# A change to a kernel

A Trainium2 kernel in raw Bass. Each change is traced through the code before it is run; then its result is given, and at the end why.

## The inputs

The reference program's inputs, by name, type and shape:

~~~text
x: float32 [8, 256, 128]
ctx_1024: float32 [8, 256, 128]
L0_attn_W_qkv: float32 [384, 128]
L0_attn_b_qkv: float32 [384]
L0_attn_W_out: float32 [128, 128]
L0_attn_b_out: float32 [128]
L0_xattn_Wq: float32 [128, 128]
L0_xattn_bq: float32 [128]
L0_xattn_Wk: float32 [128, 128]
L0_xattn_bk: float32 [128]
L0_xattn_Wv: float32 [128, 128]
L0_xattn_bv: float32 [128]
L0_ffn_scores: float32 [512, 8]
L0_ffn_expert_weights: float32 [512, 2]
L0_ffn_top_experts: int32 [512, 2]
L0_ffn_w1: float32 [128, 1024]
L0_ffn_w2: float32 [1024, 128]
L1_attn_W_qkv: float32 [384, 128]
L1_attn_b_qkv: float32 [384]
L1_xattn_Wq: float32 [128, 128]
L1_xattn_bq: float32 [128]
L1_xattn_Wk: float32 [128, 128]
L1_xattn_bk: float32 [128]
L1_xattn_Wv: float32 [128, 128]
L1_xattn_bv: float32 [128]
L1_xattn_Wo: float32 [128, 128]
L1_xattn_bo: float32 [128]
L1_ffn_routing_token: float32 [128]
L1_ffn_gamma_l: float32 [128]
L1_ffn_w1_l: float32 [64, 128]
L1_ffn_b1_l: float32 [64]
L1_ffn_w2_l: float32 [128, 64]
L1_ffn_b2_l: float32 [128]
L1_ffn_gamma_h: float32 [128]
L1_ffn_w1_h: float32 [512, 128]
L1_ffn_b1_h: float32 [512]
L1_ffn_w2_h: float32 [128, 512]
L1_ffn_b2_h: float32 [128]
~~~

## The kernel

This version passes the check below. Parts that the changes do not touch are left out, as marked.

~~~python
import concourse.bass as bass
from concourse import mybir
from contextlib import ExitStack
import numpy as np
fp32 = mybir.dt.float32
bf16 = mybir.dt.bfloat16
int32 = mybir.dt.int32
ALU = mybir.AluOpType
ACT = mybir.ActivationFunctionType
AX = mybir.AxisListType
B, S, D = 8, 256, 128
# ... lines 12 to 17 stand in the diff
L = 4
FT = 4
NF = 8
NC = 5
KEFF = 144.0
TOPK = 128
NEVER = -3e38
TOP_HALVES_AHEAD = (3, 1)
# ... lines 26 to 29 left out
LN2 = float(np.log(2.0))
# ... lines 31 to 34 left out
AHEAD_C = 3
SELF = (0, 2)
def build(nc, t):
    ctx = ExitStack()
    with ctx:
        def sb(name, shape, dt=fp32):
            return ctx.enter_context(nc.sbuf_tensor(name + "_sb", shape, dt))
        def ps(name, shape, dt=fp32):
            return ctx.enter_context(nc.psum_tensor(name, shape, dt))
        def sem(name):
            return ctx.enter_context(nc.semaphore(name))
        x_all = sb("x_all", [P, B * NT, D])
        ctxT = sb("ctxT", [P, B * S])
# ... lines 48 to 54 stand in the diff
        stats = sb("stats", [P, 2, NT, 6])
        mv = sb("mv", [P, 2, NT, 2])
        rstd = sb("rstd", [P, 2, NT])
        xn = sb("xn", [P, 2, NT, D])
        xnT = sb("xnT", [P, 2, S])
# ... lines 60 to 66 stand in the diff
        probT = sb("probT", [P, 8, NT, S])
        uT = sb("uT", [P, 2, NG, S])
        den_inv = sb("den_inv", [P, NT, H])
        o_tok = sb("o_tok", [P, 2, NT, D])
        oT = sb("oT", [P, 2, S])
        k_ctx = sb("k_ctx", [P, B * S])
        v_ctx = sb("v_ctx", [P, B, NT, D])
# ... lines 74 to 96 left out
        z_rstd = sb("z_rstd", [P, B, NT])
        s_junk = sb("s_junk", [P, D])
        rnorm = sb("rnorm", [P, B, NT])
        xr = sb("xr", [P, 2, NT, D])
        xrT = sb("xrT", [P, B * S])
        d_w1 = sb("d_w1", [P, NC, P])
        d_b1 = sb("d_b1", [P, NC])
# ... lines 104 to 113 stand in the diff
        s_row = row()
        shifted = row()
        e_row = row()
        k_inv = sb("k_inv", [B, S])
        min_junk = row()
        level = sb("level", [B, 2])
        exponent = sb("exponent", [B, 1], int32)
# ... lines 121 to 123 left out
        at_one = row()
        n_at_one = sb("n_at_one", [B, 1])
        place = row()
        highest = row()
        inv_level = sb("inv_level", [B, 1])
        score = row()
        work = [row(), row()]
# ... lines 131 to 148 stand in the diff
            sem("stats_ready"), sem("mv_ready"), sem("rstd_step"), sem("rstd_ready"), sem("xn_ready"))
# ... lines 150 to 156 stand in the diff
        s2_psum, exp_ready, pv_psum, uT_ready = sem("s2_psum"), sem("exp_ready"), sem("pv_psum"), sem("uT_ready")
        u_psum, inv_ready, o_ready = sem("u_psum"), sem("inv_ready"), sem("o_ready")
        oT_psum, oT_ready, y_psum = sem("oT_psum"), sem("oT_ready"), sem("y_psum")
        biased, x_ready = sem("biased"), sem("x_ready")
        causal_step = sem("causal_step")
        sc_psum, mask_step, negmax1_ready, bias_ready, prob_ready = (
            sem("sc_psum"), sem("mask_step"), sem("negmax1_ready"), sem("bias_ready"), sem("prob_ready"))
        probT_psum, probT_ready, o1_psum, inv1_ready, x_mid = (
            sem("probT_psum"), sem("probT_ready"), sem("o1_psum"), sem("inv1_ready"), sem("x_mid"))
        f_in, f_stats_ready, f_mv_ready, f_rstd_ready, f_xn_ready = (
            sem("f_in"), sem("f_stats_ready"), sem("f_mv_ready"), sem("f_rstd_ready"), sem("f_xn_ready"))
        f_xnT_psum, f_xnT_ready, f_h_psum, f_h_ready, f_y_psum, f_wsum_ready, f_x = (
            sem("f_xnT_psum"), sem("f_xnT_ready"), sem("f_h_psum"), sem("f_h_ready"), sem("f_y_psum"), sem("f_wsum_ready"), sem("f_x"))
        d_in, d_folded, s_tok_ready, z_stats_ready, z_mv_ready, z_ready, rn_step, rn_ready = (
            sem("d_in"), sem("d_folded"), sem("s_tok_ready"), sem("z_stats_ready"), sem("z_mv_ready"), sem("z_ready"), sem("rn_step"), sem("rn_ready"))
        xr_ready, xrT_psum, xrT_ready, light_bias = sem("xr_ready"), sem("xrT_psum"), sem("xrT_ready"), sem("light_bias")
        d_h_psum, d_h_ready, d_y_psum, light_done, heavy_copied, heavy_ready = (
            sem("d_h_psum"), sem("d_h_ready"), sem("d_y_psum"), sem("light_done"), sem("heavy_copied"), sem("heavy_ready"))
        shift_step, top_step, pick_step, score_step = sem("shift_step"), sem("top_step"), sem("pick_step"), sem("score_step")
        s_row_psum, s_row_ready, chain, shifted_ready, e_ready = (
            sem("s_row_psum"), sem("s_row_ready"), sem("chain"), sem("shifted_ready"), sem("e_ready"))
        weight_ready, w_psum, w_ready, x_final = (
            sem("weight_ready"), sem("w_psum"), sem("w_ready"), sem("x_final"))
        out_done = [sem(f"out_done{i}") for i in range(4)]
        block = ctx.enter_context(nc.Block())
        MANY = (0, B)
        def has(n, lo):
            return lo <= n < lo + B
        def prepared(i, lo):
            if lo == 0 and i + 3 < B + AHEAD:
                return i + 3
            if lo == B and lo + AHEAD_C <= i + 3 < lo + B:
                return item(i + 3)
            return None
        def v_count(n):
            return n + 1 if n < B else max(B, n + 1 - B)
        def in_middle(n):
            return B + AHEAD <= n < 3 * B + AHEAD_C
# ... lines 195 to 202 left out
            return m if m < B else m + 2 * B
        def batch(n):
            return n % B if n < 2 * B else (n + FT // NT) % B
        def tiles(n):
            return slice(NT * batch(n), NT * batch(n) + NT)
        def last_tiles(b):
            return tiles(3 * B + b)
# ... lines 210 to 215 stand in the diff
            return s1_ps[b % 2][:, 0, :].rearrange("p (t d) -> p t d", d=D)
        def light_bank(b):
            return (prep_ps, out_ps2)[b % 2][:, 0, :].rearrange("p (t d) -> p t d", d=D)
        def split(eng, m):
            n, u = m, m % 2
            eng.wait_ge(part1_ready, n + 1)
            eng.tensor_tensor(rest[:, :, :], qkf[:, u], parts[:, u, :, 0, :], ALU.subtract).then_inc(rest_ready, 1)
            eng.tensor_tensor(parts[:, u, :, 1, :], qkf[:, u], parts[:, u, :, 0, :], ALU.subtract).then_inc(rest_ready, 1)
            eng.wait_ge(rest_ready, 2 * n + 2)
            eng.tensor_tensor(parts[:, u, :, 2, :], rest[:, :, :], parts[:, u, :, 1, :], ALU.subtract).then_inc(parts_ready, 1)
            eng.wait_ge(parts_ready, n + 1)
        @block.sync
        def _(sp):
            def load_x(c):
                tiles = slice(4 * c, 4 * c + 4)
                sp.dma_start(x_all[:, tiles, :], t["x"].rearrange("b (t p) d -> p (b t) d", p=P)[:, tiles, :]).then_inc(x_in[c], 16)
            load_x(0)
            sp.dma_start(w_att[:, 0:1, :, :], t["w_att"][0:1].rearrange("l w p d -> p l w d")).then_inc(w_in, 16)
# ... lines 234 to 243 stand in the diff
            def load_ctx(part):
                half = slice(part * B * S // 2, (part + 1) * B * S // 2)
                sp.dma_start(ctxT[:, half], t["ctxT"][:, half]).then_inc(ctx_in[part], 16)
            load_ctx(0)
            def load_for_later(i):
                if i == -2:
                    load_ctx(1)
# ... lines 251 to 253 left out
                if i == 0:
                    sp.dma_start(w_att[:, 2:L, :, :], t["w_att"][2:L].rearrange("l w p d -> p l w d")).then_inc(w_rest_in, 16)
                if i == 3:
                    sp.dma_start(f_w1[:, :, :], t["f_w1"]).then_inc(f_in, 16)
                    sp.dma_start(f_ew[:, :, :], t["f_ew"]).then_inc(f_in, 16)
                if i == 4:
                    sp.dma_start(f_w2[:, :, :], t["f_w2"]).then_inc(f_in, 16)
                if i == 5:
                    for dst, name in ((d_w1[:, :, :], "d_w1"), (d_b1[:, :], "d_b1"), (gamma[:, :], "gamma")):
                        sp.dma_start(dst, t[name]).then_inc(d_in, 16)
                if i == 6:
# ... lines 265 to 296 stand in the diff
                sp.dma_start(t["out"].rearrange("b (t p) d -> p (b t) d", p=P)[:, two, :], x_all[:, two, :]).then_inc(out_done[c], 16)
            for c in range(4):
                sp.wait_ge(out_done[c], 16)
        @block.gpsimd
        def _(pool):
            pool.memset(ident[:, :], 0.0).then_inc(pool_const, 1)
            pool.memset(minus_half[:, :], -0.5).then_inc(pool_const, 1)
            pool.wait_ge(pool_const, 2)
            pool.affine_select(out=ident[:, :], in_=ident[:, :], compare_op=ALU.not_equal, fill=1.0, base=0,
                               pattern=[[-1, P]], channel_multiplier=1).then_inc(pool_const, 1)
            pool.wait_ge(pool_const, 3)
            pool.tensor_copy(ident_bf[:, :], ident[:, :]).then_inc(pool_const, 1)
            pool.memset(causal[:, :], 0.0).then_inc(causal_step, 1)
# ... lines 310 to 315 stand in the diff
                pool.tensor_scalar(rstd[:, u, :], mv[:, u, :, 1], EPS, None, ALU.add).then_inc(rstd_step, 1)
                pool.wait_ge(rstd_step, n + 1)
                pool.tensor_tensor(rstd[:, u, :], rstd[:, u, :], minus_half[:, 0:NT], ALU.pow).then_inc(rstd_ready, 1)
            def add_bias(m):
                n = item(m)
                l = n // B
                if m == 0:
# ... lines 323 to 325 left out
                pool.tensor_tensor(x2, x2, b_vo[:, l, 1:2, :].broadcast_to([P, NT, D]), ALU.add).then_inc(biased, 1)
            def v_ctx_bias(b):
                pool.wait_ge(kv_copied, 2 * b + 2)
                pool.tensor_tensor(v_ctx[:, b], v_ctx[:, b], b_vo[:, 1, 0:1, :].broadcast_to([P, NT, D]), ALU.add).then_inc(v_ctx_ready, 1)
            def z_norms(b):
# ... lines 331 to 347 left out
                pool.tensor_tensor(x2, x2, d_b2[:, 1:2, :].broadcast_to([P, NT, D]), ALU.add).then_inc(light_bias, 1)
# ... lines 349 to 353 left out
            for lo in MANY:
                if lo == B:
                    for n in range(B, 3 * B + AHEAD_C):
                        rstd_step_(n)
                        if n == B + 6:
                            f_rstd_step()
                for n in range(lo, lo + B):
# ... lines 361 to 366 stand in the diff
                        split(pool, n)
                    if lo == 0 and B // 2 > n - 3 >= 0:
                        v_ctx_bias(2 * (n - 3))
                        v_ctx_bias(2 * (n - 3) + 1)
            for b in range(3, B):
                z_norms(b)
            for b in range(B):
                pool.wait_ge(heavy_copied, b + 1)
                h2 = heavy[:, NT * b:NT * b + NT, :]
                pool.tensor_tensor(h2, h2, d_b2[:, 0:1, :].broadcast_to([P, NT, D]), ALU.add).then_inc(heavy_ready, 1)
        @block.scalar
        def _(act):
            def exps(n, h):
                c = H * n + h
                act.wait_ge(s2_psum, c + 1)
                if c >= 8:
                    act.wait_ge(pv_psum, c // G - 1)
                act.activation(probT[:, c % 8], s2_ps[c % 2][:, :, :], ACT.Exp, scale=DH ** -0.5).then_inc(exp_ready, 1)
            def xnT_copy(n):
                bank = pv_ps[0] if in_middle(n) else prep_ps
                act.wait_ge(xnT_psum, n + 1)
                if n >= 2:
                    if (n - 2) // B == 1:
                        act.wait_ge(qk_psum, n - 1)
                    else:
                        act.wait_ge(v_psum, v_count(n - 2))
                act.activation(xnT[:, n % 2, :], bank[:, 0, :], ACT.Copy).then_inc(xnT_ready, 1)
# ... lines 394 to 405 left out
            def kv_copy(b):
                act.wait_ge(kv_psum, b + 1)
                act.activation(k_ctx[:, S * b:S * b + S], s2_ps[b % 2][:, 0, :], ACT.Identity,
                               bias=b_qk[:, 1, 1:2]).then_inc(kv_copied, 1)
                act.activation(v_ctx[:, b].rearrange("p t d -> p (t d)"), s2_ps[b % 2][:, 1, :], ACT.Copy).then_inc(kv_copied, 1)
            def max_copy(n, hf):
                act.wait_ge(maxT_psum, 2 * n + hf + 1)
                if n >= 2:
                    act.wait_ge(max_in[(n - 2) % 3][hf], 16 * ((n - 2) // 3 + 1))
                act.activation(maxrow[:, n % 2, hf, :], prep_bf[0:8, 0, 0:S], ACT.Copy).then_inc(maxT_ready, 1)
# ... lines 416 to 428 stand in the diff
            def hidden(q, f):
                c = NC * q + f
                act.wait_ge(d_h_psum, c + 1)
                if q >= 2:
                    act.wait_ge(d_y_psum, 4 * (q - 1))
                act.activation(d_hT[:, q % 2, f, :], up_bank(c), ACT.Gelu, bias=d_b1[:, f:f + 1]).then_inc(d_h_ready, 1)
            def oT_copy(n):
# ... lines 436 to 438 left out
                act.activation(oT[:, n % 2, :], out_ps[:, 0:S], ACT.Copy).then_inc(oT_ready, 1)
            def softmax_exps(n):
# ... lines 441 to 444 left out
                for k in range(NT):
                    w = P if n >= 2 * B and k == 0 else S
                    act.activation(prob[:, r % 2, k, 0:w], s1_ps[r % 2][:, k, 0:w], ACT.Exp, bias=negbias[:, r % 2, k:k + 1],
                                   scale=D ** -0.5, accum_out=den[:, r % 2, k:k + 1]).then_inc(prob_ready, 1)
            def probT_copy(n):
# ... lines 450 to 454 left out
                act.activation(probT1[:, r % 2, 0:w], s2_ps[r % 2][:, :, :].rearrange("p t q -> p (t q)")[:, 0:w],
                               ACT.Copy).then_inc(probT_ready, 1)
            def f_xnT_copy():
                act.wait_ge(f_xnT_psum, 1)
                act.activation(f_xnT[:, :], prep_ps[:, :, :].rearrange("p t q -> p (t q)"), ACT.Copy).then_inc(f_xnT_ready, 1)
            def expert_gelus(first, end):
                for f in range(first, end):
                    act.wait_ge(f_h_psum, f + 1)
                    act.activation(f_hT[:, f, :], s2_ps[f % 2][:, :, :].rearrange("p t q -> p (t q)"),
                                   ACT.Gelu_apprx_tanh).then_inc(f_h_ready, 1)
            for lo in MANY:
# ... lines 466 to 494 left out
                for i in steps_of(lo):
                    x = prepared(i, lo)
                    for h in range(H):
                        if has(i, lo):
                            exps(i, h)
                        if i == 2 * B and h in UP_AT:
                            if ups == 0:
                                act.wait_ge(d_in, 96)
                                act.wait_ge(s2_psum, 2 * H * B)
                            hidden(0, ups)
                            ups += 1
                        if h == 3 and has(i, lo):
                            max_copy(i, 1)
                        if h == 4 and has(i, lo):
                            place_max(i, 1)
                        if h == 1 and has(i - 1, lo):
                            u_copy(i - 1, 1)
                        if h == 3 and x is not None:
                            xnT_copy(x)
                        if h in KV_AT.get(i, ()):
                            kv_copy(kv_done)
# ... lines 516 to 522 stand in the diff
                        if h == 12 and has(i + 1, lo):
                            place_max(i + 1, 0)
                        if h == 11 and has(i - 1, lo):
                            oT_copy(i - 1)
                        if h == 0 and lo == B and has(i - 3, lo):
                            xrT_copy(i - 3 - B)
            def shift_exp(j):
                act.wait_ge(shifted_ready, j + 1)
                act.activation(e_row[:, :], shifted[:, :], ACT.Exp).then_inc(e_ready, 1)
            def branch_copies(q):
                for b in (2 * q, 2 * q + 1):
                    act.wait_ge(d_y_psum, 2 * b + 1)
                    act.activation(heavy[:, NT * b:NT * b + NT, :], heavy_bank(b), ACT.Copy).then_inc(heavy_copied, 1)
                    act.wait_ge(d_y_psum, 2 * b + 2)
                    act.activation(x_all[:, last_tiles(b), :], light_bank(b), ACT.Copy).then_inc(light_done, 1)
            for q in range(4):
                for f in range(NC):
                    if (q, f) == SHIFT_AT:
                        shift_exp(1)
                    if q >= 1:
                        hidden(q, f)
                if q == 0:
                    xrT_copy(B - 1)
                    shift_exp(0)
                if q >= 1:
                    branch_copies(q - 1)
# ... lines 549 to 556 stand in the diff
                dve.memset(v_aug[:, slots, :, :, DH:DH + 1].rearrange("p s t h d -> p (s t h) d"), 1.0).then_inc(v_aug_ready, 1)
            prepare_v_aug(slice(0, 2), 0)
            def ln_stats(n):
                u, l = n % 2, n // B
                if l == 0 and n % 2 == 0:
                    dve.wait_ge(x_in[n // 2], 16)
                if l == 1:
# ... lines 564 to 579 left out
                    dve.wait_ge(xnT_psum, n - 1)
                for k in range(NT):
                    i = dve.tensor_scalar(xn[:, u, k, :], x_all[:, tiles(n).start + k, :], mv[:, u, k, 0:1], rstd[:, u, k:k + 1],
                                          ALU.subtract, ALU.mult)
                    if k == NT - 1:
                        i.then_inc(xn_ready, 1)
            def part1(m):
# ... lines 587 to 593 stand in the diff
            def v_copy(m):
                n = item(m)
                dve.wait_ge(v_psum, v_count(n))
                if m == 0:
                    dve.wait_ge(w_in, 48)
                if m in (0, 2):
                    dve.wait_ge(v_aug_ready, m + 2)
                if m >= 4:
                    dve.wait_ge(pv_psum, NG * (m - 3))
                bank = pv_ps[1] if in_middle(n) else prep_ps
                for k in range(NT):
                    i = dve.tensor_tensor(v_aug[:, m % 4, k, :, 0:DH], bank[:, 0, k * D:(k + 1) * D].rearrange("p (h d) -> p h d", d=DH),
                                          b_vo[:, n // B, 0, :].rearrange("p (h d) -> p h d", d=DH), ALU.add)
                    if k == NT - 1:
                        i.then_inc(v_ready, 1)
            def row_max(n, h):
                c = H * n + h
# ... lines 611 to 617 stand in the diff
                dve.wait_ge(u_psum, 2 * n + k + 1)
                if n >= 2 and k == 0:
                    dve.wait_ge(oT_psum, n - 1)
                u4 = out_ps[:, :].rearrange("p (h d) -> p h d", d=32)
                dve.reciprocal(den_inv[:, k, :], u4[:, :, DH]).then_inc(inv_ready, 1)
                dve.wait_ge(inv_ready, 2 * n + k + 1)
                dve.tensor_tensor(o_tok[:, u, k, :].rearrange("p (h d) -> p h d", d=DH), u4[:, :, 0:DH],
                                  den_inv[:, k, :].unsqueeze(2).broadcast_to([P, H, DH]), ALU.mult).then_inc(o_ready, 1)
# ... lines 626 to 630 left out
            def v_copy_one(n):
                r = n - B
                dve.wait_ge(v_psum, v_count(n))
                if r >= 2:
                    dve.wait_ge(o1_psum, r - 1)
                bank = pv_ps[1] if in_middle(n) else prep_ps
                dve.tensor_tensor(v_one[:, r % 2], bank[:, 0, :].rearrange("p (t d) -> p t d", d=D),
                                  b_vo[:, n // B, 0:1, :].broadcast_to([P, NT, D]), ALU.add).then_inc(v_ready, 1)
            def softmax_bias(n):
                r = n - B
                sc = s1_ps[r % 2]
                dve.wait_ge(sc_psum, r + 1)
                if n >= 2 * B:
# ... lines 644 to 647 left out
                    dve.tensor_reduce(negbias_raw[:, r % 2, 0:1], sc[:, 0, 0:P], axis=AX.X, op=ALU.max,
                                      negate=True).then_inc(negmax1_ready, 1)
                    dve.tensor_reduce(negbias_raw[:, r % 2, 1:2], sc[:, 1, :], axis=AX.X, op=ALU.max,
                                      negate=True).then_inc(negmax1_ready, 1)
                else:
                    dve.tensor_reduce(negbias_raw[:, r % 2, :], sc[:, :, :], axis=AX.X, op=ALU.max,
# ... lines 654 to 719 left out
            def fold_gamma():
                dve.wait_ge(d_in, 96)
                dve.tensor_scalar(d_w1[:, 0:NC - 1, :], d_w1[:, 0:NC - 1, :], gamma[:, 0:1], D ** 0.5, ALU.mult, ALU.mult).then_inc(d_folded, 1)
                dve.tensor_scalar(d_w1[:, NC - 1, :], d_w1[:, NC - 1, :], gamma[:, 1:2], D ** 0.5, ALU.mult, ALU.mult).then_inc(d_folded, 1)
                dve.memset(ones[:, :], 1.0).then_inc(s_row_ready, 1)
                dve.memset(k_inv[:, :], 1.0 / KEFF).then_inc(s_row_ready, 1)
                dve.memset(level[:, 0:1], S / KEFF * float(np.exp(LEVEL0))).then_inc(chain, 1)
            for lo in MANY:
# ... lines 728 to 756 left out
                for i in steps_of(lo):
                    x = prepared(i, lo)
                    for h in range(H):
# ... lines 760 to 762 left out
                        if has(i + 1, lo):
# ... lines 764 to 766 left out
                        if h == 3 and i == -3:
                            prepare_v_aug(slice(2, 4), 2)
                        if h == 4 and has(i - 1, lo):
                            normalise(i - 1, 0)
                        if h == 7 and has(i - 1, lo):
                            normalise(i - 1, 1)
                        if h == at(lo, 9, 8) and x is not None and has(i + 3, lo):
                            part1(i + 3)
                        if h == 14 and x is not None:
                            if has(i + 3, lo):
                                v_copy(i + 3)
                        if h == 15 and has(i - 1, lo):
                            residual(i - 1)
                        if lo == B and has(i - 2, lo):
# ... lines 781 to 787 left out
            dve.tensor_copy(s_row[:, :], pv_ps[0][0:B, 0, :]).then_inc(s_row_ready, 1)
            dve.wait_ge(s_row_ready, 3)
            dve.tensor_reduce(shift[:, :], s_row[:, :], axis=AX.X, op=ALU.max).then_inc(s_row_ready, 1)
# ... lines 791 to 807 left out
            for j, count in enumerate(BLOCKS):
# ... lines 809 to 835 left out
                dve.tensor_scalar(level[:, a:a + 1], level[:, a:a + 1], float(np.exp(LEVEL0)), None, ALU.mult).then_inc(chain, 1)
# ... lines 837 to 864 left out
            dve.tensor_copy(w_tok[:, :, :].rearrange("p t b -> p (t b)"), pv_ps[1][:, 0, 0:NT * B]).then_inc(w_ready, 1)
            dve.wait_ge(w_ready, 1)
            for b in range(B):
                for k in range(NT):
# ... lines 869 to 873 left out
                    dve.scalar_tensor_tensor(out=x1, in0=heavy[:, c, :], scalar=w_tok[:, k, b:b + 1], in1=x1,
                                             op0=ALU.mult, op1=ALU.add).then_inc(x_final, 1)
        @block.tensor
        def _(pe):
            pe.wait_ge(pool_const, 4)
            def xn_transpose(n):
                u = n % 2
                bank = pv_ps[0] if in_middle(n) else prep_ps
# ... lines 882 to 885 left out
            def qk_project(n):
# ... lines 887 to 894 left out
                pe.matmul(prep_ps[:, 1, :], w_att[:, l, 1, :], xnT[:, u, :] if l in SELF else ctxT[:, S * batch(n):S * batch(n) + S],
                          start=True, stop=True).then_inc(qk_psum, 1)
            def kv_project(b):
# ... lines 898 to 904 left out
                pe.matmul(s2_ps[b % 2][:, 0, :], w_att[:, 1, 1, :], ctxT[:, first:first + S], start=True, stop=True)
                for k in range(NT):
                    i = pe.matmul(s2_ps[b % 2][:, 1, k * D:(k + 1) * D], ctxT[:, first + k * P:first + (k + 1) * P], w_att[:, 1, 2, :],
                                  start=True, stop=True)
                i.then_inc(kv_psum, 1)
            def v_project(n):
                u, l = n % 2, n // B
                bank = pv_ps[1] if in_middle(n) else prep_ps
                for k in range(NT):
# ... lines 914 to 931 stand in the diff
                    i = pe.transpose(prep_bf[0:8, 0, k * P:(k + 1) * P], negmax[:, n % 2, k, 8 * hf:8 * hf + 8], ident_bf[:, :])
                i.then_inc(maxT_psum, 1)
            def scores(n, h):
                c, s3 = H * n + h, n % 3
                if h % 8 == 0:
# ... lines 937 to 955 stand in the diff
                if k == 0:
                    pe.wait_ge(uT_ready, 2 * n + 2)
                    if n >= 1:
                        pe.wait_ge(x_ready, n)
                else:
                    pe.wait_ge(o_ready, 2 * n + 1)
                for g in range(NG):
                    i = pe.transpose(out_ps[:, g * P:(g + 1) * P], uT[:, n % 2, g, k * P:(k + 1) * P], ident[:, :])
# ... lines 964 to 980 left out
            def up(q, chunks=range(NC)):
                for f in chunks:
                    c = NC * q + f
# ... lines 984 to 987 left out
            def scores_one(n):
# ... lines 989 to 992 left out
                for k in range(NT):
                    w = P if n >= 2 * B and k == 0 else S
                    keys = k_ctx[:, S * batch(n):S * batch(n) + S] if n < 2 * B else qkf[:, u, 1, 0:w]
                    i = pe.matmul(s1_ps[r % 2][:, k, 0:w], qkf[:, u, 0, k * P:(k + 1) * P], keys, start=True, stop=True)
                i.then_inc(sc_psum, 1)
            def prob_tiles(n):
                tiles = [(0, 0), (1, 0), (1, 1)] if n >= 2 * B else [(0, 0), (1, 0), (1, 1), (0, 1)]
                return [(q, k, c * P) for c, (q, k) in enumerate(tiles)]
            def prob_transpose(n):
# ... lines 1002 to 1005 left out
                bank = s2_ps[r % 2][:, :, :].rearrange("p t q -> p (t q)")
# ... lines 1007 to 1009 left out
            def weighted_sum_one(n):
# ... lines 1011 to 1014 left out
                else:
                    pe.wait_ge(v_ready, v_count(n))
# ... lines 1017 to 1035 left out
            def expert_up(f):
                if f >= 2:
                    pe.wait_ge(f_h_ready, f - 1)
                pe.matmul(s2_ps[f % 2][:, :, :].rearrange("p t q -> p (t q)"), f_w1[:, f, :], f_xnT[:, :],
# ... lines 1040 to 1048 left out
            for lo in MANY:
                if lo == B:
                    for i in range(B, 3 * B + 1):
                        if i == B:
                            weighted_sum(B - 1, 3)
                            pe.wait_ge(max_ready, H * B)
                        expert = i == FFN_STEP
                        if i == B + 1:
                            pe.wait_ge(uT_ready, 2 * B)
# ... lines 1058 to 1075 left out
                        for n in ahead(i, 2):
                            pe.wait_ge(xnT_ready, n)
                            if i == B:
                                pe.wait_ge(uT_ready, 2 * B - 1)
                            xn_transpose(n)
                        if i == B:
                            u_transpose(B - 1, 1)
                            pe.wait_ge(exp_ready, H * B)
# ... lines 1084 to 1090 left out
                        for n in ahead(i, 1):
                            if n >= 2 * B:
                                pe.wait_ge(v_ready, v_count(n - 1))
                                v_project(n)
                        if expert:
                            pe.wait_ge(f_h_ready, NF)
                        if B <= i < 3 * B:
                            prob_transpose(i)
                        if i == B:
                            o_transpose(B - 1)
                            out_project(B - 1)
                    pe.wait_ge(prob_ready, NT * 2 * B)
                ups = 0
                prep_free = (qk_ready, 2 * (3 * B + AHEAD_C)) if lo else None
                kv_done = 0 if lo == 0 else B
                for i in steps_of(lo):
                    x = prepared(i, lo)
                    if i == B:
                        pe.wait_ge(probT_ready, 2 * B)
                        pe.wait_ge(xnT_ready, 3 * B + AHEAD_C)
                        pe.wait_ge(v_ready, v_count(3 * B + AHEAD_C - 1))
                        pe.wait_ge(x_mid, 2 * B)
                    if x == B:
                        pe.wait_ge(w_rest_in, 16)
                    for h in range(H):
                        if (i, h) == (0, 0):
# ... lines 1117 to 1124 stand in the diff
                                pe.wait_ge(xrT_ready, 2)
                                pe.wait_ge(max_ready, 2 * H * B)
                            up(0, [ups])
                            ups += 1
                        if h == 1 and has(i - 1, lo):
                            weighted_sum(i - 1, 3)
                        if h == 3 and has(i, lo):
                            if prep_free:
# ... lines 1133 to 1135 left out
                        if h == 3 and has(i - 1, lo):
# ... lines 1137 to 1142 left out
                        if h % G == 1 and h >= G and has(i, lo):
                            weighted_sum(i, h // G - 1)
                        if h == 6 and has(i - 1, lo):
# ... lines 1146 to 1149 left out
                        if h == 11 and has(i - 1, lo):
                            o_transpose(i - 1)
                        if h == 10 and has(i + 1, lo):
# ... lines 1153 to 1159 left out
                        if h == 14 and x is not None and x // B != 1:
# ... lines 1161 to 1163 left out
                            prep_free = (v_ready, v_count(x))
                        if h == 15 and has(i - 1, lo):
                            out_project(i - 1)
                        if h == 15 and lo == B and has(i - 2, lo) and i - 2 < lo + B - 1:
# ... lines 1168 to 1172 left out
            pe.wait_ge(v_ready, v_count(4 * B - 1))
            pe.wait_ge(maxT_ready, 4 * B)
            pe.wait_ge(max_ready, 2 * H * B)
            pe.wait_ge(exp_ready, 2 * H * B)
            pe.wait_ge(uT_ready, 4 * B)
            def weight_transpose():
                pe.wait_ge(weight_ready, 1)
                for k in range(NT):
                    i = pe.transpose(pv_ps[1][:, 0, k * B:(k + 1) * B], weight[:, k * P:(k + 1) * P], ident[0:B, 0:B])
                i.then_inc(w_psum, 1)
            def down(q):
                pe.wait_ge(xrT_ready, B)
                for e in range(2):
                    b = 2 * q + e
                    pe.wait_ge(d_h_ready, NC * (q + 1))
# ... lines 1188 to 1190 left out
                    toks = [slice((NT * e + k) * P, (NT * e + k + 1) * P) for k in range(NT)]
                    for k in range(NT):
                        for f in range(NC - 1):
                            i = pe.matmul(heavy_bank(b)[:, k, :], d_hT[:, q % 2, f, toks[k]], d_w2[:, f, :],
                                          start=(f == 0), stop=(f == NC - 2))
# ... lines 1196 to 1199 left out
                    for k in range(NT):
                        pe.matmul(light_bank(b)[:, k, :], ident[:, :], x_all[:, last_tiles(b).start + k, :], start=True, stop=False)
                        i = pe.matmul(light_bank(b)[:, k, :], d_hT[:, q % 2, NC - 1, toks[k]], d_w2[:, NC - 1, :],
# ... lines 1203 to 1205 left out
            for k in range(NT):
                i = pe.transpose(pv_ps[0][0:B, 0, k * P:(k + 1) * P], s_tok[:, :, k], ident[:, :])
            i.then_inc(s_row_psum, 1)
            pe.wait_ge(xrT_ready, B - 1)
            xr_transpose(B - 1)
            for q in range(5):
                if 1 <= q < 4:
                    pe.wait_ge(xrT_ready, 2 * q + 2)
                    up(q)
                if q >= 1:
                    down(q - 1)
# ... lines 1217 to 1223 stand in the diff
    none, nob = np.zeros((D, D), np.float32), np.zeros(D, np.float32)
    w3, b3 = i["L1_attn_W_qkv"].T, i["L1_attn_b_qkv"]
    out["w_att"] = np.stack([
        np.stack([wqkv[:, 0:D][:, perm], wqkv[:, D:2 * D][:, perm], wqkv[:, 2 * D:], i["L0_attn_W_out"].T]),
        np.stack([i["L0_xattn_Wq"], i["L0_xattn_Wk"], i["L0_xattn_Wv"], none]),
        np.stack([w3[:, 0:D], w3[:, D:2 * D], w3[:, 2 * D:], none]),
        np.stack([i["L1_xattn_Wq"][:, perm], i["L1_xattn_Wk"][:, perm], i["L1_xattn_Wv"], i["L1_xattn_Wo"]])])
    out["b_qk"] = np.stack([np.stack([bqkv[0:D][perm], bqkv[D:2 * D][perm]], -1),
                            np.stack([i["L0_xattn_bq"], i["L0_xattn_bk"]], -1),
                            np.stack([b3[0:D], b3[D:2 * D]], -1),
                            np.stack([i["L1_xattn_bq"][perm], i["L1_xattn_bk"][perm]], -1)], 1)
    out["b_vo"] = np.stack([np.stack([bqkv[2 * D:], i["L0_attn_b_out"]]), np.stack([i["L0_xattn_bv"], nob]),
                            np.stack([b3[2 * D:], nob]), np.stack([i["L1_xattn_bv"], i["L1_xattn_bo"]])])
    out["f_w1"] = i["L0_ffn_w1"].reshape(D, NF, P)
    out["f_w2"] = i["L0_ffn_w2"].reshape(NF, P, D).transpose(1, 0, 2)
    out["f_ew"] = i["L0_ffn_expert_weights"].reshape(FT, P, 2).transpose(1, 0, 2)
    out["d_w1"] = np.concatenate([i["L1_ffn_w1_h"].T, pad(i["L1_ffn_w1_l"].T, 1)], 1).reshape(D, NC, P)
    out["d_w2"] = np.concatenate([i["L1_ffn_w2_h"].T, pad(i["L1_ffn_w2_l"].T, 0)], 0).reshape(NC, P, D).transpose(1, 0, 2)
    out["d_b1"] = np.concatenate([i["L1_ffn_b1_h"], pad(i["L1_ffn_b1_l"], 0)]).reshape(NC, P).T
    out["d_b2"] = np.stack([i["L1_ffn_b2_h"], i["L1_ffn_b2_l"]])
    out["gamma"] = np.stack([i["L1_ffn_gamma_h"], i["L1_ffn_gamma_l"]], -1)
    out["route"] = i["L1_ffn_routing_token"]
    return {k: np.ascontiguousarray(v) for k, v in out.items()}
def kernel(**inputs):
    import concourse.bacc as bacc
    from concourse.bass_utils import run_bass_kernel_spmd
    arrays = laid_out({k: np.asarray(v) for k, v in inputs.items()})
    nc = bacc.Bacc("TRN2", target_bir_lowering=False, num_devices=1)
    dram = {k: nc.dram_tensor(k, a.shape, mybir.dt.from_np(a.dtype), kind="ExternalInput").ap() for k, a in arrays.items()}
    dram["out"] = nc.dram_tensor("out", (B, S, D), fp32, kind="ExternalOutput").ap()
# ... lines 1254 to 1256 left out
~~~

## The check

Each version is built for the chip and then run in the instruction-level simulator with its race detector on. The run must end, and the outputs must be finite and agree with the reference within bounds. A version can fail by a data race, a semaphore race, a deadlock, NaN or inf, wrong values, a read of memory that it has not written, or a refusal by the build. The simulator fills memory that was never written with NaN and refuses most reads of bytes that still belong to an earlier tile.

## Change 1, to the kernel above

~~~diff
--- before.py
+++ after.py
@@ -12,6 +12,11 @@
 P = 128
 NT = S // P
 H, DH = 16, 8
+HP = H // 2
+ROWS = P // 2
+MAXROW = ROWS - 2
+TERMS = ((0, 0), (0, 1), (0, 2), (1, 0), (1, 1), (2, 0))
+STACKED = 16 * 2 * len(TERMS)
 G = 4
 NG = H // G
 EPS = 1e-5
@@ -48,7 +53,7 @@
         ident = sb("ident", [P, P])
         ident_bf = sb("ident_bf", [P, P], bf16)
         minus_half = sb("minus_half", [P, FT])
-        fill = sb("fill", [97, S], bf16)
+        one_rows = sb("one_rows", [2, S], bf16)
         w_att = sb("w_att", [P, L, 4, D])
         b_qk = sb("b_qk", [P, L, 2])
         b_vo = sb("b_vo", [P, L, 2, D])
@@ -60,7 +65,9 @@
         qkf = sb("qkf", [P, 2, 2, S])
         rest = sb("rest", [P, 2, S])
         parts = sb("parts", [P, 2, 2, 3, S], bf16)
-        stack = sb("stack", [P, 3, 2, H, S], bf16)
+        stack = sb("stack", [P, 3, 2, HP, S], bf16)
+        def max_rows(s3, a):
+            return stack[MAXROW::ROWS, s3, a]
         v_aug = sb("v_aug", [P, 4, NT, H, 32])
         negmax = sb("negmax", [P, 2, NT, H], bf16)
         maxrow = sb("maxrow", [DH, 2, 2, S], bf16)
@@ -104,10 +111,11 @@
         d_w2 = sb("d_w2", [P, NC, D])
         d_b2 = sb("d_b2", [P, 2, D])
         gamma = sb("gamma", [P, 2])
-        stack_free = stack[:, :, :, :, :].rearrange("p s a h n -> p (s a h n)").bitcast(fp32)
+        late = sb("late", [P, 8 * NC * P + 11 * S])
+        stack_free = late[:, :]
         d_hT = stack_free[:, 0:8 * NC * P].rearrange("p (u f q) -> p u f q", u=2, f=NC)
-        heavy = stack_free[:, 8 * NC * P:8 * NC * P + B * S].rearrange("p (t d) -> p t d", d=D)
-        rows_free = iter(range(8 * NC * P + B * S, 3 * H * S, S))
+        heavy = ctxT[:, :].rearrange("p (t d) -> p t d", d=D)
+        rows_free = iter(range(8 * NC * P, 8 * NC * P + 11 * S, S))
         def row():
             first = next(rows_free)
             return stack_free[0:B, first:first + S]
@@ -131,18 +139,17 @@
         top8 = sb("top8", [B, 8])
         weight = row()
         w_tok = sb("w_tok", [P, NT, B])
-        s1_ps = [ps(f"s1_ps{i}", [P, NT, S]) for i in range(2)]
+        s1_ps = [ps(f"s1_ps{i}", [P, NT, S]) for i in range(3)]
         s2_ps = [ps(f"s2_ps{i}", [P, NT, S]) for i in range(2)]
-        pv_ps = [ps(f"pv_ps{i}", [P, 2, S]) for i in range(2)]
+        pv_ps = [ps("pv_ps", [P, 2, S]), s1_ps[2]]
         prep_ps = ps("prep_ps", [P, 2, S])
         out_ps = ps("out_ps", [P, 512])
         prep_bf = prep_ps[:, :, :].bitcast(bf16)
-        scratch = [nc.dram_tensor(f"scratch{i}", [2, 3, DH, H, S], bf16).ap() for i in range(2)]
         x_in = [sem(f"x_in{i}") for i in range(4)]
         w_in, w_cross_in, w_rest_in = sem("w_in"), sem("w_cross_in"), sem("w_rest_in")
         ctx_in = [sem(f"ctx_in{i}") for i in range(2)]
         kv_psum, kv_copied, v_ctx_ready = sem("kv_psum"), sem("kv_copied"), sem("v_ctx_ready")
-        fill_ready = sem("fill_ready")
+        ones_ready, stack_clear = sem("ones_ready"), sem("stack_clear")
         filled = [sem(f"filled{i}") for i in range(3)]
         v_aug_ready, pool_const = sem("v_aug_ready"), sem("pool_const")
         stats_ready, mv_ready, rstd_step, rstd_ready, xn_ready = (
@@ -150,7 +157,6 @@
         xnT_psum, xnT_ready, qk_psum, qk_ready = sem("xnT_psum"), sem("xnT_ready"), sem("qk_psum"), sem("qk_ready")
         part1_ready, rest_ready, parts_ready = sem("part1_ready"), sem("rest_ready"), sem("parts_ready")
         v_psum, v_ready = sem("v_psum"), sem("v_ready")
-        scratch_in = [sem(f"scratch_in{i}") for i in range(2)]
         stacked = [sem(f"stacked{i}") for i in range(3)]
         s1_psum, max_ready, maxT_psum, maxT_ready = sem("s1_psum"), sem("max_ready"), sem("maxT_psum"), sem("maxT_ready")
         max_in = [[sem(f"max_in{i}{hf}") for hf in range(2)] for i in range(3)]
@@ -210,6 +216,8 @@
         def many(n):
             return n if n < B else n - 2 * B
         out_ps2 = out_ps[:, :].rearrange("p (t q) -> p t q", q=S)
+        def max_column(h):
+            return h // 8 * 8 + h % 2 * 4 + h // 2 % 4
         def up_bank(c):
             return (s1_ps if c < NC else s2_ps)[c % 2][:, :, :].rearrange("p t q -> p (t q)")
         def heavy_bank(b):
@@ -234,10 +242,9 @@
             sp.dma_start(b_qk[:, :, :], t["b_qk"]).then_inc(w_in, 16)
             sp.dma_start(b_vo[:, :, :, :].rearrange("p l w d -> p (l w d)"), t["b_vo"].rearrange("l w d -> (l w d)").partition_broadcast(P)).then_inc(w_in, 16)
             def fill_stack(s3):
-                sp.dma_start(stack[6 * DH:96, s3].rearrange("p a h n -> p (a h) n"),
-                             fill[6 * DH:96, :].unsqueeze(1).broadcast_to([96 - 6 * DH, 2 * H, S])).then_inc(filled[s3], 16)
-                sp.dma_start(stack[96:97, s3, 1], fill[96:97, :].unsqueeze(1).broadcast_to([1, H, S])).then_inc(filled[s3], 16)
-            sp.wait_ge(fill_ready, 2)
+                sp.wait_ge(stack_clear, s3 + 1)
+                sp.dma_start(max_rows(s3, 1), one_rows[:, :].unsqueeze(1).broadcast_to([2, HP, S])).then_inc(filled[s3], 16)
+            sp.wait_ge(ones_ready, 1)
             fill_stack(0)
             load_x(1)
             sp.dma_start(w_att[:, 1:2, :, :], t["w_att"][1:2].rearrange("l w p d -> p l w d")).then_inc(w_cross_in, 16)
@@ -265,32 +272,20 @@
                     sp.dma_start(d_w2[:, :, :], t["d_w2"]).then_inc(d_in, 16)
                     sp.dma_start(d_b2[:, :, :].rearrange("p l d -> p (l d)"), t["d_b2"].rearrange("l d -> (l d)").partition_broadcast(P)).then_inc(d_in, 16)
                     sp.dma_start(route[:, :], t["route"].partition_broadcast(P)).then_inc(d_in, 16)
-            def bounce(n):
+            def load_stack(n):
                 u, s3 = n % 2, n % 3
                 sp.wait_ge(parts_ready, n + 1)
-                if n >= 2:
-                    sp.wait_ge(stacked[(n - 2) % 3], 96 * ((n - 2) // 3 + 1))
-                sp.dma_start(scratch[u].rearrange("a j d h n -> (d h) (a j) n"),
-                             parts[:, u].rearrange("p a j n -> p (a j) n")).then_inc(scratch_in[u], 16)
-            def load_stack(n):
-                u, s3 = n % 2, n % 3
-                sp.wait_ge(scratch_in[u], 16 * (n // 2 + 1))
                 if n >= 3:
                     sp.wait_ge(s2_psum, H * (n - 2))
-                for r, m, j in ((0, 3, 0), (3, 2, 1), (5, 1, 2)):
-                    sp.dma_start(stack[DH * r:DH * (r + m), s3, 1], scratch[u][1, 0:m].rearrange("j d h n -> (j d) h n")
-                                 ).then_inc(stacked[s3], 16)
-                    sp.dma_start(stack[DH * r:DH * (r + m), s3, 0].rearrange("p h n -> p (h n)"),
-                                 scratch[u][0, j:j + 1].rearrange("j d h n -> j d (h n)").broadcast_to([m, DH, H * S])
-                                 ).then_inc(stacked[s3], 16)
+                for r, (jq, jk) in enumerate(TERMS):
+                    for a, j in ((0, jq), (1, jk)):
+                        sp.dma_start(stack[r::DH, s3, a], parts[:, u, a, j, :]).then_inc(stacked[s3], 16)
             for lo in MANY:
                 for i in range(lo - 3, lo + B):
-                    if has(i + 2, lo):
-                        load_stack(i + 2)
+                    if has(i + 3, lo):
+                        load_stack(i + 3)
                     if lo == 0:
                         load_for_later(i)
-                    if has(i + 3, lo):
-                        bounce(i + 3)
             for c in range(4):
                 sp.wait_ge(x_final, 4 * c + 4)
                 two = slice(last_tiles(2 * c).start, last_tiles(2 * c + 1).stop)
@@ -310,6 +305,9 @@
             pool.wait_ge(causal_step, 1)
             pool.affine_select(out=causal[:, :], in_=causal[:, :], compare_op=ALU.is_ge, fill=-1e30, base=0,
                                pattern=[[-1, P]], channel_multiplier=1).then_inc(causal_step, 1)
+            def clear_stack(s3):
+                pool.memset(stack[:, s3].rearrange("p a h n -> p (a h n)").bitcast(fp32), 0.0).then_inc(stack_clear, 1)
+            clear_stack(0)
             def rstd_step_(n):
                 u = n % 2
                 pool.wait_ge(mv_ready, NT * (n + 1))
@@ -361,6 +359,8 @@
                     if n < B or n >= B + AHEAD_C:
                         rstd_step_(item(n))
                     add_bias(n)
+                    if n in (0, 1):
+                        clear_stack(n + 1)
                     if lo == B and n >= lo + 5:
                         z_norms(n - lo - 5)
                     if n not in FIRST:
@@ -416,13 +416,12 @@
             def place_max(n, hf):
                 u, s3 = n % 2, n % 3
                 act.wait_ge(maxT_ready, 2 * n + hf + 1)
-                act.dma_start(stack[96:97, s3, 0, 8 * hf:8 * hf + 8, :],
-                             maxrow[:, u, hf, :]).then_inc(max_in[s3][hf], 16)
+                act.dma_start(max_rows(s3, 0)[:, HP // 2 * hf:HP // 2 * (hf + 1), :], maxrow[:, u, hf, :]).then_inc(max_in[s3][hf], 16)
             def u_copy(n, gb):
                 act.wait_ge(pv_psum, NG * n + 2 * gb + 2)
                 if n >= 2:
                     act.wait_ge(u_psum, 2 * (n - 1))
-                act.activation(uT[:, n % 2, 2 * gb:2 * gb + 2, :], pv_ps[gb][:, :, :], ACT.Copy).then_inc(uT_ready, 1)
+                act.activation(uT[:, n % 2, 2 * gb:2 * gb + 2, :], pv_ps[0][:, :, :], ACT.Copy).then_inc(uT_ready, 1)
             def xrT_copy(b):
                 act.wait_ge(xrT_psum, b + 1)
                 act.activation(xrT[:, S * b:S * b + S], prep_ps[:, 0, :], ACT.Copy).then_inc(xrT_ready, 1)
@@ -516,7 +515,7 @@
                             kv_done += 1
                         if h == 7 and x is not None:
                             qk_copy(x)
-                        if h == 13 and has(i, lo):
+                        if h == 10 and has(i, lo):
                             u_copy(i, 0)
                         if h == 11 and has(i + 1, lo):
                             max_copy(i + 1, 0)
@@ -549,8 +548,7 @@
             branch_copies(3)
         @block.vector
         def _(dve):
-            dve.memset(fill[0:96, :], 0.0).then_inc(fill_ready, 1)
-            dve.memset(fill[96:97, :], 1.0).then_inc(fill_ready, 1)
+            dve.memset(one_rows[:, :], 1.0).then_inc(ones_ready, 1)
             def prepare_v_aug(slots, count):
                 dve.memset(v_aug[:, slots].rearrange("p s t h d -> p (s t h d)"), 0.0).then_inc(v_aug_ready, 1)
                 dve.wait_ge(v_aug_ready, count + 1)
@@ -587,7 +585,7 @@
                 u = m % 2
                 dve.wait_ge(qk_ready, 2 * item(m) + 2)
                 if m >= 2:
-                    dve.wait_ge(scratch_in[u], 16 * (m // 2))
+                    dve.wait_ge(stacked[(m - 2) % 3], STACKED * ((m - 2) // 3 + 1))
                 dve.tensor_copy(parts[:, u, :, 0, :], qkf[:, u]).then_inc(part1_ready, 1)
                 if m in FIRST:
                     split(dve, m)
@@ -611,7 +609,7 @@
                 dve.wait_ge(s1_psum, c + 1)
                 if h == 0 and n >= 2:
                     dve.wait_ge(maxT_psum, 2 * (n - 1))
-                dve.tensor_reduce(negmax[:, n % 2, :, h], s1_ps[c % 2][:, :, :], axis=AX.X, op=ALU.max,
+                dve.tensor_reduce(negmax[:, n % 2, :, max_column(h)], s1_ps[c % 3][:, :, :], axis=AX.X, op=ALU.max,
                                   negate=True).then_inc(max_ready, 1)
             def normalise(n, k):
                 u = n % 2
@@ -914,18 +912,21 @@
                     src = xnT[:, u, k * P:(k + 1) * P] if l in SELF else ctxT[:, S * batch(n) + k * P:S * batch(n) + (k + 1) * P]
                     i = pe.matmul(bank[:, 0, k * D:(k + 1) * D], src, w_att[:, l, 2, :], start=True, stop=True)
                 i.then_inc(v_psum, 1)
-            def scores_for_max(n, h):
-                c, s3 = H * n + h, n % 3
-                if h == 0:
-                    pe.wait_ge(stacked[s3], 96 * (n // 3 + 1))
+            def scores_for_max(n, hp):
+                c, s3 = H * n + 2 * hp, n % 3
+                if hp == 0:
+                    pe.wait_ge(stacked[s3], STACKED * (n // 3 + 1))
                     if n < 3:
-                        pe.wait_ge(filled[s3], 32)
+                        pe.wait_ge(filled[s3], 16)
                 if c >= 2:
                     pe.wait_ge(max_ready, c - 1)
                 for k in range(NT):
-                    i = pe.matmul(s1_ps[c % 2][:, k, :], stack[0:96, s3, 0, h, k * P:(k + 1) * P], stack[0:96, s3, 1, h, :],
-                                  start=True, stop=True)
-                i.then_inc(s1_psum, 1)
+                    for p in range(2):
+                        rows = slice(ROWS * p, ROWS * p + MAXROW)
+                        i = pe.matmul(s1_ps[(c + p) % 3][:, k, :], stack[rows, s3, 0, hp, k * P:(k + 1) * P], stack[rows, s3, 1, hp, :],
+                                      start=True, stop=True)
+                        if k == NT - 1:
+                            i.then_inc(s1_psum, 1)
             def max_transpose(n, hf):
                 pe.wait_ge(max_ready, H * n + 8 * hf + 8)
                 for k in range(NT):
@@ -937,19 +938,20 @@
                     pe.wait_ge(max_in[s3][h // 8], 16 * (n // 3 + 1))
                 if c >= 2:
                     pe.wait_ge(exp_ready, c - 1)
-                for k in range(NT):
-                    i = pe.matmul(s2_ps[c % 2][:, k, :], stack[0:97, s3, 1, h, k * P:(k + 1) * P], stack[0:97, s3, 0, h, :],
+                rows = slice(ROWS * (h % 2), ROWS * (h % 2) + MAXROW + 1)
+                for k in range(NT):
+                    i = pe.matmul(s2_ps[c % 2][:, k, :], stack[rows, s3, 1, h // 2, k * P:(k + 1) * P], stack[rows, s3, 0, h // 2, :],
                                   start=True, stop=True)
                 i.then_inc(s2_psum, 1)
             def weighted_sum(n, g):
                 pe.wait_ge(exp_ready, H * n + G * (g + 1))
                 if g == 0:
                     pe.wait_ge(v_ready, v_count(item(n)))
-                if g % 2 == 0 and n >= 1:
-                    pe.wait_ge(uT_ready, 2 * (n - 1) + g // 2 + 1)
+                if g % 2 == 0 and n + g >= 1:
+                    pe.wait_ge(uT_ready, 2 * n + g // 2)
                 for k in range(NT):
                     for j in range(G):
-                        i = pe.matmul(pv_ps[g // 2][32 * j:32 * j + 32, g % 2, :], v_aug[:, n % 4, k, G * g + j, :],
+                        i = pe.matmul(pv_ps[0][32 * j:32 * j + 32, g % 2, :], v_aug[:, n % 4, k, G * g + j, :],
                                       probT[:, (G * g + j) % 8, k, :], start=(k == 0), stop=(k == NT - 1))
                 i.then_inc(pv_psum, 1)
             def u_transpose(n, k):
@@ -1117,8 +1119,8 @@
                             pe.wait_ge(kv_copied, 2 * B)
                         if has(i, lo):
                             scores(i, h)
-                        if has(i + 1, lo):
-                            scores_for_max(i + 1, h)
+                        if has(i + 1, lo) and h % 2 == 0:
+                            scores_for_max(i + 1, h // 2)
                         if i == 2 * B and h in UP_AT:
                             if ups == 0:
                                 pe.wait_ge(d_folded, 2)
@@ -1217,7 +1219,7 @@
 def laid_out(i):
     def pad(a, axis):
         return np.concatenate([a, np.zeros(a.shape[:axis] + (P - a.shape[axis],) + a.shape[axis + 1:], a.dtype)], axis)
-    perm = np.arange(D).reshape(H, DH).T.reshape(-1)
+    perm = np.arange(D).reshape(HP, 2, DH).transpose(1, 2, 0).reshape(-1)
     wqkv = i["L0_attn_W_qkv"].T
     bqkv = i["L0_attn_b_qkv"]
     out = {"x": i["x"], "ctxT": i["ctx_1024"].reshape(B * S, D).T}
~~~

### Trace

1. Inventory, in diff order.
 - Constants HP=8, ROWS=64, MAXROW=62, six TERMS, STACKED=192.
 - `fill` becomes `one_rows` [2,256]. `stack` shrinks to [P,3,2,8,256] and `max_rows` is added.
 - `late` holds `d_hT` and the rows; `heavy` moves onto `ctxT`.
 - PSUM: three `s1_ps`, one real `pv_ps`, and `pv_ps[1]` is `s1_ps[2]`. The DRAM scratch goes.
 - Semaphores `ones_ready` and `stack_clear` arrive; `fill_ready` and `scratch_in` go.
 - `max_column`, `fill_stack`, `load_stack` and `clear_stack` are new or rewritten; `place_max` and `u_copy` change.
 - `part1` waits on `stacked`; `row_max` uses three banks; `scores_for_max`, `scores` and `weighted_sum` are rewritten; `perm` changes.

2. Layout. `perm` puts (parity, d, hp) on partition 64·parity + 8·d + hp. `stack[r::DH, s3, a]` has 16 partitions r+8q with 8·256 elements each. Source order (q, hp, n) matches destination order. Rows used are 8d+0..5. Row 62 = 8·7+6 and row 126 are never written by a load, and `stack[62::64]` names exactly those two. The partition step is in dim 0, as the Trainium skill's DMA page requires. Layout holds.

3. Maxima. For h=0..7, `max_column` gives 0,4,1,5,2,6,3,7, so row = parity·4 + hp. `place_max` sends 8 rows to 2 partitions × 4 slots, hp 0..3 for hf=0 and 4..7 for hf=1. This agrees with `h // 2` in `scores`. Contractions use rows 0:62 and 0:63, or 64:126 and 64:127; start partition 64 is legal.

4. Space. PSUM is 3+2+1+1+1 = 8 banks, exactly full. SBUF loses 24576 bytes per partition in `stack` and gains 31744 in `late`, net +7168. The full total cannot be formed because lines 74 to 96 are left out. Calls of `row()`: s_row, shifted, e_row, min_junk, at_one, place, highest, score, two work, weight = 11, matching 11·S as far as printed.

5. Does `clear_stack` race with the loads? Slot 0: sync waits `stack_clear` 1 before `fill_stack(0)`, hence before every later load. Slot 1: `load_stack(1)` is issued at i=-2 and waits only for `parts_ready` 2. GpSimd issues rstd(0), `clear_stack(1)`, then rstd(1). Item 1's parts need rstd(1), whose completion needs every Q7 core to have passed its share of the clear. Slot 2 follows in the same way through rstd(2). Ordered.

6. Removed bounce. `part1(2)` waits `stacked[0]` 192, all twelve DMAs of item 0; `part1(5)` waits `stacked[0]` 384. `load_stack(3)` waits `s2_psum` 16, so item 0's scores have left slot 0. The next increments of a slot semaphore need later parts, so no foreign increment meets a wait.

7. Bank rotation of maxima. At c=2 the banks are 2 and 0 and `max_ready` 1 frees head 0. At c=4 they are 1 and 2, and count 3 frees heads 1 and 2. In general banks c and c+1 were last used by c-3 and c-2, and count c-1 covers both. The two row tiles of one pair use different banks, which the row-tile rule in the Trainium skill's PSUM page needs.

8. Single `pv_ps[0]`. g=0 waits `uT_ready` 2n, the second copy of n-1; g=2 waits 2n+1, the first copy of n. For n=0 these are none and 1; for n=7, 14 and 15. ScalarE's `u_copy(i, 0)` at h=10 needs group 1, issued by TensorE at h=9 from exps 0..7. No cycle.

9. Entering the middle phase, `xn_transpose` writes `pv_ps[0]` after only `uT_ready, 2 * B - 1`, while `u_copy(7,1)`, count 16, now reads that bank. Is it open? `u_transpose(B - 1, 1)` follows directly and its k=0 partner must come earlier, in left-out lines; k=0 waits `uT_ready` 2n+2 = 16. That likely orders it. For `pv_ps[1]`, `max_ready, H * B` retires all readers of `s1_ps[2]`.

10. Leaving the middle phase. `v_project` of items through 26 (3B+AHEAD_C-1) writes `pv_ps[1]`, which is `s1_ps[2]`; `v_copy(10)` on VectorE reads it for item 26. In the second MANY phase, `scores_for_max(8, 0)` is issued under `has(i + 1, lo)` at i=7. There c = 128 and 128 % 3 = 2, so the very first matmul writes `s1_ps[2]`.

11. What orders that write after `v_copy(10)`? Its waits are `stacked[2]` at 576 and `max_ready` 127. The latter was met before the middle phase. The printed `pe.wait_ge(v_ready, v_count(3 * B + AHEAD_C - 1))` sits under `if i == B`, one whole step later. `prob_ready` 32 covers ScalarE reading `s1_ps[0]` and `[1]`. Before `v_project(26)` the printed wait is for item 25's copy. The old code wrote only banks `s1_ps[0]` and `[1]` in step 7, so the late wait sufficed for `pv_ps[1]`.

12. Does `stacked[2]` carry the order? It needs `parts_ready` 9, hence `part1(8)` on VectorE. Item 24's parts do not depend on item 26's V copy unless VectorE queues `part1(8)` after `v_copy(10)`. Lines 728 to 756 are left out, so that order stays open. `prep_free` counts `qk_ready`, not `v_ready`.

13. Tail. `heavy` overwrites `ctxT` after `d_y_psum`, later on TensorE than the last projection. `weight_transpose` into `pv_ps[1]` follows `max_ready` 256. Both close.

14. Weighing. Layout, counts and the GpSimd clears hold. The exposed place is bank `s1_ps[2]` at c=128: the maxima matmul against `v_copy(10)`, with the `v_ready` wait placed a step too late. Expected is an unordered PSUM access there, with the caution that left-out VectorE order might cover it.

Verdict before the run: it fails with a data race (chance of passing: 42 in 100).

### Result

The version failed with a data race.

~~~text
PsumBankConflict: PSUM bank conflict (core 0): DVE READ(s1_ps2) and the earlier PE WRITE(s1_ps2) both use PSUM bank 2, partitions 0-31, and nothing orders them: the earlier instruction is PE instruction #1249 and engine DVE is only synchronized with PE instructions through #1246.
Prior Instruction I-5950 :  PE Matmult out=[dt.float32@s1_ps2_set+256:[[512, 128], [1, 256]]] in=[dt.bfloat16@stack_sb_set+10240:[[12288, 62], [1, 256]], dt.bfloat16@stack_sb_set+8320:[[12288, 62], [1, 128]]] start_tensor_calc=True stop_tensor_calc=True tile_size=(64, 128) tile_position=(0, 0)  update:S[s1_psum]++1
Current Instruction I-3251 : DVE TensorTensor wait:S[pv_psum]>=28 out=[dt.float32@v_aug_sb_set+2048:[[4096, 128], [32, 16], [1, 8]]] in=[dt.float32@s1_ps2_set:[[512, 128], [1, 128]], dt.float32@b_vo_sb_set+768:[[1024, 128], [1, 128]]] op=AluOpType.add 
~~~

## Trying a fix

Steps 10 and 11 found this: PE #1249 writes `s1_ps2` from `stack` slot 2, `scores_for_max(8, 0)`; the DVE read waiting for `pv_psum` 28 is `v_copy(10)`. Step 12's open order does not cover it. The `v_ready` wait must precede step 7.

~~~diff
--- before.py
+++ after.py
@@ -1103,4 +1103,5 @@
                             out_project(B - 1)
                     pe.wait_ge(prob_ready, NT * 2 * B)
+                    pe.wait_ge(v_ready, v_count(3 * B + AHEAD_C - 1))
                 ups = 0
                 prep_free = (qk_ready, 2 * (3 * B + AHEAD_C)) if lo else None
@@ -1111,5 +1112,4 @@
                         pe.wait_ge(probT_ready, 2 * B)
                         pe.wait_ge(xnT_ready, 3 * B + AHEAD_C)
-                        pe.wait_ge(v_ready, v_count(3 * B + AHEAD_C - 1))
                         pe.wait_ge(x_mid, 2 * B)
                     if x == B:
~~~

`v_count(26)` is 19, the increment of `v_copy(10)`, so every middle reader of `s1_ps[2]` ends before c = 128 writes it. The new risk is a deadlock if VectorE queues `v_copy(10)` behind `row_max(8, 0)`; at i = 7 `prepared` gives None, so the copy likely stands in lines 728 to 756, ahead of the steps. A fault in the second phase or tail may still be hidden, which is the larger doubt. Chance of passing: 83 in 100.

The patched version passed the check.

The run confirms that TensorE can wait for `v_copy(10)` before step 7 without deadlock; the patched version was not run on a chip. The patch cures the fault: the printed write it first holds back is the one that needs the bank. Dropping the wait under `if i == B:` was not tested alone. The forecast guessed at lines 728 to 756.

## Why change 1 failed

A bank with two names needs the last reader under one name ordered before the first writer under the other. The Trainium skill's PSUM page asks for a guard by bank and quadrant, not by address. Before the change `pv_ps[1]` was a bank of its own, which no maxima wrote. On a chip (not run) the k = 0 matmul can overwrite columns 0:128 before they are read, and overlap in one bank and quadrant raises `PSUM_COLLISION`.

The trace in hindsight. The forecast was right, and by the real cause. Steps 10 and 11 decided it, and their numbers hold. Step 11's "only" is too wide: in step 7 `max_transpose(8, 0)` also writes `prep_bf`, since it waits for `max_ready` 136 and must precede `scores(8, 0)`; that write does not touch `pv_ps[1]`, so the conclusion stands. The message settles step 12: no path through `parts_ready` or `stacked[2]` ordered the pair. Step 9 leaned on left-out lines for `u_copy(7,1)`; the patched version keeps that code unchanged, and the simulator raised nothing there. Step 4's SBUF total rested on left-out lines; the build accepted it.

To carry over. When a change makes one PSUM bank serve two names, find the first write after every change of name and check that some chain of waits puts the other name's last reader before it; a wait later in the same loop is too late.
